# Tensor-engine ordering ahead of the dense FFN output projection in the T5 layer loop

A Trainium2 kernel in raw Bass, reviewed for correctness before it was run.

## The reference

~~~python
import numpy as np
import jax
import jax.numpy as jnp
def _softmax(x, axis=-1):
    return jax.nn.softmax(x, axis=axis)
def _gelu(x):
    return jax.nn.gelu(x, approximate=True)
def _silu(x):
    return jax.nn.silu(x)
def _sigmoid(x):
    return jax.nn.sigmoid(x)
def _layernorm(x, axis=-1, eps=1e-05):
    m = jnp.mean(x, axis=axis, keepdims=True)
    v = jnp.var(x, axis=axis, keepdims=True)
    return (x - m) / jnp.sqrt(v + eps)
def _scatter_add(tgt, idx, src, axis=0):
    return tgt.at[idx].add(src)
def _segment_sum(src, seg, n):
    return jax.ops.segment_sum(src, seg, n)
kernel_name = 'mk_gnn_ffn_d1_gnn_r32_15f210'
def setup_inputs(seed: int=0):
    np.random.seed(seed)
    _w = jnp.asarray
    def _rec_inputs():
        import jax
        import jax.numpy as jnp
        _gk = jax.random.key(seed)
        x = -0.0001538 + 1 * jax.random.normal(jax.random.fold_in(_gk, 1), (256, 768), jnp.float32)
        src = jax.random.randint(jax.random.fold_in(_gk, 2), (8192,), 0, 256, jnp.int32)
        dst = jax.random.randint(jax.random.fold_in(_gk, 3), (8192,), 0, 256, jnp.int32)
        _o = jnp.argsort(dst, stable=True)
        src = src[_o]
        dst = dst[_o]
        return (x, src, dst)
    x, src, dst = _rec_inputs()
    def _L0_gnn_setup():
        import jax, jax.numpy as jnp
        import numpy as np
        NEG_SLOPE = 0.2
        EPS = 1e-16
        N_NODES = 256
        N_EDGES = 2048
        D_IN = 768
        D_HID = 768
        H1 = 8
        H2 = 1
        def gat_layer(x, W, a_s, a_d, b, edge_index, concat):
            n = x.shape[0]
            H, C = a_s.shape
            h = (x @ W).reshape(n, H, C)
            src, dst = (edge_index[0], edge_index[1])
            alpha_s = jnp.einsum('nhc,hc->nh', h, a_s)
            alpha_d = jnp.einsum('nhc,hc->nh', h, a_d)
            e = jax.nn.leaky_relu(alpha_s[src] + alpha_d[dst], NEG_SLOPE)
            m = jax.ops.segment_max(e, dst, num_segments=n)
            e = jnp.exp(e - m[dst])
            denom = jax.ops.segment_sum(e, dst, num_segments=n)
            alpha = e / (denom[dst] + EPS)
            msg = h[src] * alpha[:, :, None]
            out = jax.ops.segment_sum(msg, dst, num_segments=n)
            out = out.reshape(n, H * C) if concat else out.mean(axis=1)
            return out + b
        key = jax.random.key(seed)
        ks = jax.random.split(key, 10)
        x = jax.random.normal(ks[0], (N_NODES, D_IN), dtype=jnp.float32)
        edge_list = jax.random.randint(ks[1], (2, N_EDGES), 0, N_NODES, dtype=jnp.int32)
        s = 0.05
        W1 = jax.random.normal(ks[2], (D_IN, H1 * D_HID), dtype=jnp.float32) * s
        a_src1 = jax.random.normal(ks[3], (H1, D_HID), dtype=jnp.float32) * s
        a_dst1 = jax.random.normal(ks[4], (H1, D_HID), dtype=jnp.float32) * s
        b1 = jnp.zeros((H1 * D_HID,), dtype=jnp.float32)
        W2 = jax.random.normal(ks[5], (H1 * D_HID, H2 * D_HID), dtype=jnp.float32) * s
        a_src2 = jax.random.normal(ks[6], (H2, D_HID), dtype=jnp.float32) * s
        a_dst2 = jax.random.normal(ks[7], (H2, D_HID), dtype=jnp.float32) * s
        b2 = jnp.zeros((H2 * D_HID,), dtype=jnp.float32)
        return {'x': x, 'W1': W1, 'a_src1': a_src1, 'a_dst1': a_dst1, 'b1': b1, 'W2': W2, 'a_src2': a_src2, 'a_dst2': a_dst2, 'b2': b2, 'edge_list': edge_list}
    _L0_gnn_all = _L0_gnn_setup()
    _L0_gnn_in = {k: v for k, v in _L0_gnn_all.items() if k in ('W1', 'a_src1', 'a_dst1', 'b1', 'W2', 'a_src2', 'a_dst2', 'b2')}
    del _L0_gnn_all
    def _L0_ffn_setup():
        import jax, jax.numpy as jnp
        import numpy as np
        B, S, D, F = (2, 512, 768, 96)
        L, H, DK = (4, 12, 64)
        E, K = (8, 2)
        NB, MAXD = (32, 128)
        MOE_LAYERS = (1, 3)
        EPS = 1e-06
        def t5_layer_norm(x, w):
            var = jnp.mean(x * x, axis=-1, keepdims=True)
            return w * x * jax.lax.rsqrt(var + EPS)
        def relative_position_bias(rel_emb, seq_len):
            ctx = jnp.arange(seq_len)[:, None]
            mem = jnp.arange(seq_len)[None, :]
            rel = mem - ctx
            nb = NB // 2
            buckets = (rel > 0).astype(jnp.int32) * nb
            n = jnp.abs(rel)
            max_exact = nb // 2
            is_small = n < max_exact
            nf = jnp.maximum(n, 1).astype(jnp.float32)
            large = max_exact + (jnp.log(nf / max_exact) / np.log(MAXD / max_exact) * (nb - max_exact)).astype(jnp.int32)
            large = jnp.minimum(large, nb - 1)
            buckets = buckets + jnp.where(is_small, n, large)
            return rel_emb[buckets].transpose(2, 0, 1)[None]
        def moe_ffn(x2d, gw, w1, w2):
            logits = x2d @ gw
            vals, idx = jax.lax.top_k(logits, K)
            gsc = jax.nn.softmax(vals, axis=-1)
            T = x2d.shape[0]
            cw = jnp.zeros((T, E), x2d.dtype).at[jnp.arange(T)[:, None], idx].add(gsc)
            def body(acc, xs):
                w1e, w2e, cwe = xs
                y = jax.nn.gelu(x2d @ w1e, approximate=False) @ w2e
                return (acc + cwe[:, None] * y, None)
            out, _ = jax.lax.scan(body, jnp.zeros_like(x2d), (w1, w2, cw.T))
            return out
        key = jax.random.key(seed)
        ks = list(jax.random.split(key, 16))
        def nrm(k, shape, scale=0.02):
            return jax.random.normal(k, shape, jnp.float32) * scale
        M = len(MOE_LAYERS)
        return {'x': nrm(ks[0], (B, S, D), 1.0), 'attn_q': nrm(ks[1], (L, D, H * DK)), 'attn_k': nrm(ks[2], (L, D, H * DK)), 'attn_v': nrm(ks[3], (L, D, H * DK)), 'attn_o': nrm(ks[4], (L, H * DK, D)), 'ffn_wi': nrm(ks[5], (L, D, F)), 'ffn_wo': nrm(ks[6], (L, F, D)), 'ln1': jnp.ones((L, D), jnp.float32), 'ln2': jnp.ones((L, D), jnp.float32), 'ln_f': jnp.ones((D,), jnp.float32), 'rel_emb': nrm(ks[7], (NB, H), 0.1), 'gate_w': nrm(ks[8], (M, D, E)), 'moe_w1': nrm(ks[9], (M, E, D, F)), 'moe_w2': nrm(ks[10], (M, E, F, D))}
    _L0_ffn_all = _L0_ffn_setup()
    _L0_ffn_in = {k: v for k, v in _L0_ffn_all.items() if k in ('attn_q', 'attn_k', 'attn_v', 'attn_o', 'ffn_wi', 'ffn_wo', 'ln1', 'ln2', 'ln_f', 'rel_emb', 'gate_w', 'moe_w1', 'moe_w2')}
    del _L0_ffn_all
    return {'x': x, 'src': src, 'dst': dst, 'L0_gnn_W1': _L0_gnn_in['W1'], 'L0_gnn_a_src1': _L0_gnn_in['a_src1'], 'L0_gnn_a_dst1': _L0_gnn_in['a_dst1'], 'L0_gnn_b1': _L0_gnn_in['b1'], 'L0_gnn_W2': _L0_gnn_in['W2'], 'L0_gnn_a_src2': _L0_gnn_in['a_src2'], 'L0_gnn_a_dst2': _L0_gnn_in['a_dst2'], 'L0_gnn_b2': _L0_gnn_in['b2'], 'L0_ffn_attn_q': _L0_ffn_in['attn_q'], 'L0_ffn_attn_k': _L0_ffn_in['attn_k'], 'L0_ffn_attn_v': _L0_ffn_in['attn_v'], 'L0_ffn_attn_o': _L0_ffn_in['attn_o'], 'L0_ffn_ffn_wi': _L0_ffn_in['ffn_wi'], 'L0_ffn_ffn_wo': _L0_ffn_in['ffn_wo'], 'L0_ffn_ln1': _L0_ffn_in['ln1'], 'L0_ffn_ln2': _L0_ffn_in['ln2'], 'L0_ffn_ln_f': _L0_ffn_in['ln_f'], 'L0_ffn_rel_emb': _L0_ffn_in['rel_emb'], 'L0_ffn_gate_w': _L0_ffn_in['gate_w'], 'L0_ffn_moe_w1': _L0_ffn_in['moe_w1'], 'L0_ffn_moe_w2': _L0_ffn_in['moe_w2']}
def reference(x, src, dst, L0_gnn_W1, L0_gnn_a_src1, L0_gnn_a_dst1, L0_gnn_b1, L0_gnn_W2, L0_gnn_a_src2, L0_gnn_a_dst2, L0_gnn_b2, L0_ffn_attn_q, L0_ffn_attn_k, L0_ffn_attn_v, L0_ffn_attn_o, L0_ffn_ffn_wi, L0_ffn_ffn_wo, L0_ffn_ln1, L0_ffn_ln2, L0_ffn_ln_f, L0_ffn_rel_emb, L0_ffn_gate_w, L0_ffn_moe_w1, L0_ffn_moe_w2):
    import jax
    import jax.numpy as jnp
    def _L0_gnn_ref(x, W1, a_src1, a_dst1, b1, W2, a_src2, a_dst2, b2, edge_list):
        import jax, jax.numpy as jnp
        import numpy as np
        NEG_SLOPE = 0.2
        EPS = 1e-16
        N_NODES = 256
        N_EDGES = 2048
        D_IN = 768
        D_HID = 768
        H1 = 8
        H2 = 1
        def gat_layer(x, W, a_s, a_d, b, edge_index, concat):
            n = x.shape[0]
            H, C = a_s.shape
            h = (x @ W).reshape(n, H, C)
            src, dst = (edge_index[0], edge_index[1])
            alpha_s = jnp.einsum('nhc,hc->nh', h, a_s)
            alpha_d = jnp.einsum('nhc,hc->nh', h, a_d)
            e = jax.nn.leaky_relu(alpha_s[src] + alpha_d[dst], NEG_SLOPE)
            m = jax.ops.segment_max(e, dst, num_segments=n)
            e = jnp.exp(e - m[dst])
            denom = jax.ops.segment_sum(e, dst, num_segments=n)
            alpha = e / (denom[dst] + EPS)
            msg = h[src] * alpha[:, :, None]
            out = jax.ops.segment_sum(msg, dst, num_segments=n)
            out = out.reshape(n, H * C) if concat else out.mean(axis=1)
            return out + b
        h = gat_layer(x, W1, a_src1, a_dst1, b1, edge_list, concat=True)
        h = jax.nn.elu(h)
        out = gat_layer(h, W2, a_src2, a_dst2, b2, edge_list, concat=True)
        return out
    def _L0_ffn_ref(x, attn_q, attn_k, attn_v, attn_o, ffn_wi, ffn_wo, ln1, ln2, ln_f, rel_emb, gate_w, moe_w1, moe_w2):
        import jax, jax.numpy as jnp
        import numpy as np
        B, S, D, F = (2, 512, 768, 96)
        L, H, DK = (4, 12, 64)
        E, K = (8, 2)
        NB, MAXD = (32, 128)
        MOE_LAYERS = (1, 3)
        EPS = 1e-06
        def t5_layer_norm(x, w):
            var = jnp.mean(x * x, axis=-1, keepdims=True)
            return w * x * jax.lax.rsqrt(var + EPS)
        def relative_position_bias(rel_emb, seq_len):
            ctx = jnp.arange(seq_len)[:, None]
            mem = jnp.arange(seq_len)[None, :]
            rel = mem - ctx
            nb = NB // 2
            buckets = (rel > 0).astype(jnp.int32) * nb
            n = jnp.abs(rel)
            max_exact = nb // 2
            is_small = n < max_exact
            nf = jnp.maximum(n, 1).astype(jnp.float32)
            large = max_exact + (jnp.log(nf / max_exact) / np.log(MAXD / max_exact) * (nb - max_exact)).astype(jnp.int32)
            large = jnp.minimum(large, nb - 1)
            buckets = buckets + jnp.where(is_small, n, large)
            return rel_emb[buckets].transpose(2, 0, 1)[None]
        def moe_ffn(x2d, gw, w1, w2):
            logits = x2d @ gw
            vals, idx = jax.lax.top_k(logits, K)
            gsc = jax.nn.softmax(vals, axis=-1)
            T = x2d.shape[0]
            cw = jnp.zeros((T, E), x2d.dtype).at[jnp.arange(T)[:, None], idx].add(gsc)
            def body(acc, xs):
                w1e, w2e, cwe = xs
                y = jax.nn.gelu(x2d @ w1e, approximate=False) @ w2e
                return (acc + cwe[:, None] * y, None)
            out, _ = jax.lax.scan(body, jnp.zeros_like(x2d), (w1, w2, cw.T))
            return out
        b, s, d = x.shape
        bias = relative_position_bias(rel_emb, s)
        h = x
        mi = 0
        for i in range(L):
            nx = t5_layer_norm(h, ln1[i])
            q = (nx @ attn_q[i]).reshape(b, s, H, DK)
            k = (nx @ attn_k[i]).reshape(b, s, H, DK)
            v = (nx @ attn_v[i]).reshape(b, s, H, DK)
            scores = jnp.einsum('bqhd,bkhd->bhqk', q, k) + bias
            attn = jax.nn.softmax(scores, axis=-1)
            ctx = jnp.einsum('bhqk,bkhd->bqhd', attn, v).reshape(b, s, H * DK)
            h = h + ctx @ attn_o[i]
            nx = t5_layer_norm(h, ln2[i])
            y = jax.nn.relu(nx @ ffn_wi[i]) @ ffn_wo[i]
            if i in MOE_LAYERS:
                y = y + moe_ffn(nx.reshape(-1, d), gate_w[mi], moe_w1[mi], moe_w2[mi]).reshape(b, s, d)
                mi += 1
            h = h + y
        return t5_layer_norm(h, ln_f)
    edge_index = jnp.stack([src, dst])
    x = x + _L0_gnn_ref(_layernorm(x, axis=-1), L0_gnn_W1, L0_gnn_a_src1, L0_gnn_a_dst1, L0_gnn_b1, L0_gnn_W2, L0_gnn_a_src2, L0_gnn_a_dst2, L0_gnn_b2, edge_index)
    x = x + _L0_ffn_ref(_layernorm(x, axis=-1)[None], L0_ffn_attn_q, L0_ffn_attn_k, L0_ffn_attn_v, L0_ffn_attn_o, L0_ffn_ffn_wi, L0_ffn_ffn_wo, L0_ffn_ln1, L0_ffn_ln2, L0_ffn_ln_f, L0_ffn_rel_emb, L0_ffn_gate_w, L0_ffn_moe_w1, L0_ffn_moe_w2)[0]
    return x
_drawn_inputs = setup_inputs
def setup_inputs(seed=0):
    import zlib
    import numpy as np
    out = dict(_drawn_inputs(seed))
    spreads = {'L0_gnn_b1': (0.0, 0.1),
     'L0_gnn_b2': (0.0, 0.1),
     'L0_ffn_ln1': (1.0, 0.2),
     'L0_ffn_ln2': (1.0, 0.6),
     'L0_ffn_ln_f': (1.0, 0.2)}
    factors = {'L0_ffn_rel_emb': 8.0, 'L0_ffn_gate_w': 2.716}
    for name, (base, spread) in spreads.items():
        noise = np.random.default_rng([zlib.crc32(name.encode()), seed]).standard_normal(out[name].shape)
        drawn = base * np.exp(spread * noise) if base else spread * noise
        out[name] = jnp.asarray(drawn.astype(out[name].dtype))
    for name, factor in factors.items():
        out[name] = (out[name] * factor).astype(out[name].dtype)
    return out
~~~

## The kernel before

This version read memory that it had not written, or went out of bounds:

~~~text
RuntimeError: Attempt to read data for sbuf tensor hid_hi (id: 11) accessed memory that's uninitialized
~~~

Parts that the change does not touch are left out, as marked.

~~~python
from contextlib import ExitStack, contextmanager
import numpy as np
import concourse.bass as bass
from concourse import mybir
F32 = mybir.dt.float32
F32R = mybir.dt.float32r
BF16 = mybir.dt.bfloat16
I32 = mybir.dt.int32
ALU = mybir.AluOpType
ACT = mybir.ActivationFunctionType
AX = mybir.AxisListType.X
P = 128
N = 256
NB = N // P
D = 768
KC = D // P
HALF = D // 2
SLAB = KC * HALF
E = 8192
EC = E // P
GH = 8
L = 4
H = 12
DK = 64
F = 96
NE = 8
NBUCKET = 32
RING = 4
GNN_SLABS = 4 * GH
PAIR_SLABS = 24
SLABS = GNN_SLABS + L // 2 * PAIR_SLABS + 2
REL = 2 * N - 1
BW = REL - P + 1
MASKED = -1e30
BIG = 3e38
FIRST_POS = (0, 10)
WI_POS = (8, 18)
WO_POS = (9, 23)
WI_WIDTH = (F, F + NE)
W1_POS, W2_POS = 19, 21
AHEAD = 2
POOL_SPLITS = ((7, 10, 11), (17, 20, 21, 22, 24, 25))
LAST_BANKS = (6, 4, 5)
EXPERT_BANK = (2, 1, 3, 0, 1, 2)
PB = 4
# ... lines 46 to 60 left out
def build(nc, x, src, dst, slabs, avec, a2, b1c, b2, ln1c, ln2c, lnf, rel, ident_in,
          iota_in, buckets_in, earlier_in, out):
    with ExitStack() as ctx:
        def sb(name, shape, dt=F32):
            return ctx.enter_context(nc.sbuf_tensor(name, shape, dt))
        def sem(name):
            return ctx.enter_context(nc.semaphore(name))
# ... lines 68 to 87 left out
        with ExitStack() as gctx:
            def gsb(name, shape, dt=F32):
                return gctx.enter_context(nc.sbuf_tensor(name, shape, dt))
# ... lines 91 to 149 left out
        bank = [ctx.enter_context(nc.psum_tensor(f"bank{b}", [P, 512], F32)) for b in range(8)]
        dist_dram = nc.dram_tensor("dist_dram", (P, H, REL), F32, kind="Internal").ap()
# ... lines 152 to 216 left out
        base_hi_ready = sem("base_hi_ready")
        base_lo_ready = sem("base_lo_ready")
        logitT_ready = sem("logitT_ready")
        logit_full = sem("logit_full")
# ... lines 221 to 572 left out
        def _(dve):
# ... lines 574 to 826 left out
            with own.loop(0, L // 2, 2 * dense + 11) as it:
                for par in range(2):
# ... lines 829 to 864 left out
                    if par == 0:
                        dve.wait_ge(base_hi_ready, ly + 1)
                        nc.vector.scalar_tensor_tensor(hid_lo[0:F, KC, :], bank[0][0:F, 0:N], 0.0,
                                                       hid_hi[0:F, KC, :].bitcast(F32), ALU.max, ALU.subtract)\
                            .then_inc(base_lo_ready, 1)
                        add_blocks(m + 2, ln1(ly + 1),
                                   [(out_part, it * 5 + 1), (out_part, it * 5 + 2), (out_part, it * 5 + 3),
# ... lines 872 to 878 left out
                    nc.vector.tensor_tensor(hid_lo[0:F, KC, :], base[0:F, :],
                                            hid_hi[0:F, KC, :].bitcast(F32), ALU.subtract)\
                        .then_inc(base_lo_ready, 1)
                    def expert_scaled(f):
                        if f % 3 < 2:
# ... lines 884 to 923 left out
        def _(pe):
# ... lines 925 to 1013 left out
            pe.wait_ge(pool_const, 1)
            for b in range(NB):
                nc.tensor.matmul(bank[2 + b][:, 0:N], zeros[:, 0:P], zeros[:, 0:N], start=True, stop=False)
            pe.wait_ge(x1_loaded, 32)
            for half in range(2):
                pe.wait_ge(nx_ready, 2 * half + 2)
                turn_half(0, half, h_nat[:, 0])
            def count_edges(c, side):
                pe.wait_ge(onehot_ready, c * 4 + (side + 1))
                for k in range(4):
                    for b in range(NB):
                        last = nc.tensor.matmul(bank[2 + b][:, 0:N], onehot[side][:, k, 1, b * P:(b + 1) * P],
                                                onehot[side][:, k, 0, :], start=False, stop=False)
                last.then_inc(onehot_used, 1)
            for c in range(EC // 16):
                features(0, 1, 0, groups=(c,), ready=lambda c: pe.wait_ge(act_lo_ready, c + 1))
                for side in range(4):
                    count_edges(c, side)
            for b in range(NB):
                last = nc.tensor.matmul(bank[2 + b][:, 0:N], zeros[:, 0:P], zeros[:, 0:N], start=False, stop=True)
            last.then_inc(count_full, 1)
            pe.wait_ge(small_loaded, 7 * 16)
            nc.tensor.matmul(bank[0][0:H, 0:REL], rel_sb[:, :], buckets[:, :], start=True, stop=True)\
                .then_inc(dist_full, 1)
            features(1, 1, 2, after_first=lambda: source_row(0), after_third=lambda: turn_weights(0))
            pe.wait_ge(dist_ready, 1)
            pe.wait_ge(count_ready, 2)
            for b in range(4):
                nc.tensor.matmul(bank[b][:, 0:HALF], zeros[:, 0:P], zeros[:, 0:HALF], start=True, stop=False)
            with pe.Fori(0, (GH - 2) // 2) as it:
                for u in range(2):
                    i = it * 2 + u
                    aggregate(i, u)
                    features(i + 2, i + 2, 0, after_first=lambda: source_row(i + 1))
                    second_features(i, i + 2, 2, between=lambda: turn_weights(i + 1))
            source_row(GH - 1, wait_y=False)
            aggregate(GH - 2, 0, LAST_BANKS)
            turn_weights(GH - 1)
            aggregate(GH - 1, 1, LAST_BANKS)
            second_features(GH - 2, GH, 0)
            second_features(GH - 1, GH, 2, last_head=True, hi=act_hi, lo=act_lo)
            source_row(GH, wait_y=False)
            turn_weights(GH)
            pe.wait_ge(gpT_ready, GH + 1)
            for g in range(4):
                half, d = divmod(g, 2)
                for s in range(NB):
                    last = nc.tensor.matmul(bank[g][:, 0:HALF], gpT[:, s, d * P:(d + 1) * P],
                                            h_nat[:, 0, s, cols(half)], start=s == 0, stop=s == NB - 1)
                last.then_inc(agg2_full, 1)
            def scores(ly, hd):
                j, b = divmod(hd, 2)
                rows = slice(b * DK, (b + 1) * DK)
                if hd >= 4:
                    pe.wait_ge(max_ready, ly * H + (hd - 3))
                for qb in range(NB):
                    last = nc.tensor.matmul(halves(hd % 4)[:, qb, :],
                                            qT[rows, j, qb * P:(qb + 1) * P], kT[rows, j, :],
                                            start=True, stop=True)
                last.then_inc(s_full, 1)
            def turn_probs(ly, hd):
                pe.wait_ge(p_ready, ly * H + (hd + 1))
                if hd >= 2:
                    pe.wait_ge(pT_ready, ly * H + (hd - 1))
                for kb in range(NB):
                    for qb in range(NB):
                        last = nc.tensor.transpose(halves(4 + hd % 2)[:, kb, qb * P:(qb + 1) * P],
                                                   prob[:, hd % PB, qb, kb * P:(kb + 1) * P], ident[:, :])
                last.then_inc(pT_full, 1)
            def context(ly, j):
                if j >= 2:
                    pe.wait_ge(ctx_lo_ready, ly * (H // 2) + (j - 1))
                for b in range(2):
                    hd = 2 * j + b
                    pe.wait_ge(pT_ready, ly * H + (hd + 1))
                    for kb in range(NB):
                        last = nc.tensor.matmul(bank[6 + j % 2][b * DK:(b + 1) * DK, 0:N],
                                                v_nat[:, kb, hd * DK:(hd + 1) * DK],
                                                probT[:, hd % 2, kb, :], start=kb == 0, stop=kb == NB - 1)
                last.then_inc(ctx_full, 1)
            def row_of_rms(value):
                pe.wait_ge(spread_ready, value)
                for b in range(NB):
                    last = nc.tensor.transpose(bank[3][:, b * P:(b + 1) * P], spread[:, b, :], ident[:, :])
                last.then_inc(row2_full, 1)
            turn_tokens(1, 0)
            with pe.Fori(0, L // 2) as it:
                for par in range(2):
                    ly = it * 2 + par
                    p0 = FIRST_POS[par]
                    m = it * 4 + (2 * par + 1)
                    early, late = range(0, 3), range(3, KC)
                    def low_part(pos):
                        pe.wait_ge(lo_ready[pos % RING], pair_round(it, pos))
                    low = lambda m_: lambda k: pe.wait_ge(act_lo_ready, m_ * KC + (k + 1))
                    low_part(p0)
                    r = p0 % RING
                    by_features(bank[0][:, 0:N], r, 0, P, ready=low(m), chunks=early)
                    turn_tokens(m, 1)
                    for n in (1, 2):
                        by_features(bank[n][:, 0:N], r, n * P, (n + 1) * P, chunks=early)
                    for n in range(3):
                        last = by_features(bank[n][:, 0:N], r, n * P, (n + 1) * P, chunks=late,
                                           ready=low(m) if n == 0 else None)
                        last.then_inc(slab_used if n == 2 else qk_part, 1)
                        if n == 0:
                            row_of_rms(it * 3 + (par + 1))
                    for n in range(3, 12):
                        half, c = divmod(n, 3)
                        if c == 0:
                            low_part(p0 + half)
                        if n == 3:
                            pe.wait_ge(rms_row_ready, it * 3 + (par + 1))
                        else:
                            pe.wait_ge(qk_ready, ly * 12 + (n - 3))
                        last = by_features(bank[n % 4][:, 0:N], (p0 + half) % RING, c * P, (c + 1) * P)
                        last.then_inc(slab_used if c == 2 else qk_part, 1)
                    for g in range(4):
                        half, tok = divmod(g, 2)
                        if tok == 0:
                            low_part(p0 + 4 + half)
                        if g == 3:
                            pe.wait_ge(qk_ready, ly * 12 + 12)
                            for hd in range(4):
                                scores(ly, hd)
                        last = by_tokens(g, (p0 + 4 + half) % RING, act_hi, act_lo, bank[4 + g][:, 0:HALF])
                        last.then_inc(slab_used if tok else v_part, 1)
                    pe.wait_ge(v_ready, ly * 4 + 2)
                    def first_of_o(c):
                        pe.wait_ge(ctx_lo_ready, ly * KC + (c + 1))
                        return by_tokens(0, (p0 + 6) % RING, hid_hi, hid_lo, bank[0][:, 0:HALF],
                                         chunks=range(c, c + 1))
                    for j in range(H // 2):
                        for hd in (2 * j, 2 * j + 1):
                            if hd == H - 3:
                                low_part(p0 + 6)
                                pe.wait_ge(max_ready, ly * H + 9)
                            if hd >= H - 3:
                                first_of_o(hd - (H - 3))
                            turn_probs(ly, hd)
                            if hd + 4 < H:
                                scores(ly, hd + 4)
                        if j == H // 2 - 1:
                            first_of_o(3)
                        if j == 0:
                            pe.wait_ge(v_ready, ly * 4 + 4)
                        context(ly, j)
                    for c in range(4, KC):
                        last = first_of_o(c)
                    last.then_inc(o_part, 1)
                    for g in range(1, 4):
                        half, tok = divmod(g, 2)
                        if g == 2:
                            low_part(p0 + 7)
                        if g == 3:
                            turn_tokens(m + 1, 0)
                        last = by_tokens(g, (p0 + 6 + half) % RING, hid_hi, hid_lo, bank[g][:, 0:HALF])
                        last.then_inc(slab_used if tok else o_part, 1)
                    low_part(WI_POS[par])
                    wi = WI_POS[par] % RING
                    width = WI_WIDTH[par]
                    by_features(bank[0][0:width, 0:N], wi, 0, width, width=width, ready=low(m + 1), chunks=early)
                    turn_tokens(m + 1, 1)
                    if par == 1:
                        low_part(W1_POS)
                        for f in range(2):
                            by_features(bank[EXPERT_BANK[f]][:, 0:N], W1_POS % RING, f * P, (f + 1) * P, chunks=early)
                    by_features(bank[0][0:width, 0:N], wi, 0, width, width=width, ready=low(m + 1), chunks=late)\
                        .then_inc(slab_used, 1)
                    if par == 1:
                        row_of_rms(it * 3 + 3)
                        for f in range(KC):
                            half, c = divmod(f, 3)
                            if f == 1:
                                pe.wait_ge(logitT_ready, it + 1)
                            if f == 2:
                                pe.wait_ge(rms_row_ready, it * 3 + 3)
                            if f == 3:
                                low_part(W1_POS + 1)
                                pe.wait_ge(base_ready, it + 1)
                            if f >= 4:
                                pe.wait_ge(scaled_ready, it * KC + 2)
                            last = by_features(bank[EXPERT_BANK[f]][:, 0:N], (W1_POS + half) % RING, c * P, (c + 1) * P,
                                               chunks=late if f < 2 else range(KC))
                            last.then_inc(slab_used if c == 2 else m_part, 1)
                            if f == 1:
                                for b in range(NB):
                                    last = nc.tensor.transpose(bank[6][:, b * NE:(b + 1) * NE],
                                                               logitT[F:F + NE, b * P:(b + 1) * P],
                                                               ident[F:F + NE, F:F + NE])
                                last.then_inc(logit_full, 1)
                            if f == 4:
                                for b in range(NB):
                                    pe.wait_ge(cwx_ready, it * 2 + (b + 1))
                                    for k in range(KC):
                                        last = nc.tensor.transpose(
                                            halves(4 + k // 2)[:, k % 2, b * P:(b + 1) * P],
                                            cwx[:, b, k * P:(k + 1) * P], ident[:, :])
                                        if b == NB - 1 and k % 2 == 1:
                                            last.then_inc(cwT_full, 1)
                    low_part(WO_POS[par])
                    if par == 1:
                        pe.wait_ge(scaled_ready, it * KC + 5)
                    wo = WO_POS[par] % RING
                    def base_out(g):
                        half, tok = divmod(g, 2)
                        ts = slice(tok * P, (tok + 1) * P)
                        return split3(bank[g][:, 0:HALF], hid_hi[0:F, KC, ts], hid_lo[0:F, KC, ts],
                                      w_hi[0:F, wo, cols(half)], w_lo[0:F, wo, cols(half)], True, par == 0)
                    if par == 0:
                        for g in range(4):
                            if g == 3:
                                turn_tokens(m + 2, 0)
                            base_out(g).then_inc(slab_used if g == 3 else out_part, 1)
                    else:
                        base_out(0)
                        base_out(1)
                        low_part(W2_POS)
                        for c in range(KC):
                            pe.wait_ge(m_lo_ready, it * KC + (c + 1))
                            for g in range(2):
                                last = by_tokens(g, W2_POS % RING, hid_hi, hid_lo, bank[g][:, 0:HALF],
                                                 start=False, chunks=range(c, c + 1))
                                if c == KC - 1:
                                    last.then_inc(slab_used if g else out_part, 1)
                        pe.wait_ge(scaled_ready, it * KC + KC)
                        base_out(2)
                        low_part(W2_POS + 1)
                        by_tokens(2, (W2_POS + 1) % RING, hid_hi, hid_lo, bank[2][:, 0:HALF], start=False)\
                            .then_inc(out_part, 1)
                        turn_tokens(m + 2, 0)
                        base_out(3)
                        by_tokens(3, (W2_POS + 1) % RING, hid_hi, hid_lo, bank[3][:, 0:HALF], start=False)\
                            .then_inc(slab_used, 2)
def kernel(x, src, dst, **w):
    import concourse.bacc as bacc
    from concourse.bass_utils import run_bass_kernel_spmd
    def columns(t, k=KC):
        t = np.asarray(t)
        return t.reshape(k, P, 2, t.shape[1] // 2).transpose(2, 1, 0, 3).reshape(2, P, -1)
    def g(name):
        return np.asarray(w[name])
    slabs = np.zeros((SLABS, P, SLAB), np.float32)
    at = 0
    def put(t):
        nonlocal at
        slabs[at:at + len(t), :t.shape[1], :t.shape[2]] = t
        at += len(t)
    W1, W2 = g("L0_gnn_W1"), g("L0_gnn_W2")
    put(columns(W1[:, :D]))
    put(columns(W1[:, D:2 * D]))
    for i in range(GH):
        if i + 2 < GH:
            put(columns(W1[:, (i + 2) * D:(i + 3) * D]))
        put(columns(W2[i * D:(i + 1) * D]))
    for ly in range(L):
        for name in "qkvo":
            put(columns(g("L0_ffn_attn_" + name)[ly]))
        wi = g("L0_ffn_ffn_wi")[ly]
        if ly % 2:
            wi = np.concatenate([wi, g("L0_ffn_gate_w")[ly // 2]], axis=1)
        put(wi.reshape(KC, P, -1).transpose(1, 0, 2).reshape(1, P, -1))
        if ly % 2:
            m = ly // 2
            put(columns(g("L0_ffn_moe_w1")[m].transpose(1, 0, 2).reshape(D, NE * F)))
            put(columns(g("L0_ffn_moe_w2")[m].reshape(NE * F, D)))
        put(g("L0_ffn_ffn_wo")[ly][None])
    far = np.abs(np.arange(-(N - 1), N))
    starts = list(range(1, 8)) + [int(np.ceil(8 * 2 ** (k / 2))) for k in range(8)]
    bucket = sum((far >= s).astype(np.int64) for s in starts) + 16 * (np.arange(-(N - 1), N) > 0)
    buckets = (np.arange(NBUCKET)[:, None] == bucket[None]).astype(np.float32)
    arrays = {
        "x": np.asarray(x), "src": np.asarray(src), "dst": np.asarray(dst), "slabs": slabs,
        "avec": np.stack([g("L0_gnn_a_src1"), g("L0_gnn_a_dst1")], axis=1),
        "a2": np.concatenate([g("L0_gnn_a_src2"), g("L0_gnn_a_dst2")]),
        "b1c": g("L0_gnn_b1").reshape(GH * KC, P).T,
        "b2": g("L0_gnn_b2"),
        "ln1c": np.concatenate([g("L0_ffn_ln1").reshape(-1), g("L0_ffn_ln_f")]).reshape(-1, P).T,
        "ln2c": g("L0_ffn_ln2").reshape(L * KC, P).T,
        "lnf": g("L0_ffn_ln_f"),
        "rel": g("L0_ffn_rel_emb"),
        "ident": np.eye(P, dtype=np.float32),
        "iota": np.arange(N, dtype=np.float32),
        "buckets": buckets,
        "earlier": np.tril(np.ones((NE, NE), np.float32), -1),
    }
    nc = bacc.Bacc("TRN2", target_bir_lowering=False, num_devices=1)
    ins, args = {}, []
    for name, a in arrays.items():
        a = np.ascontiguousarray(a)
        ins[f"in_{name}"] = a
        args.append(nc.dram_tensor(f"in_{name}", a.shape, mybir.dt.from_np(a.dtype),
                                   kind="ExternalInput").ap())
    out = nc.dram_tensor("out", (N, D), F32, kind="ExternalOutput").ap()
    build(nc, *args, out)
    return run_bass_kernel_spmd(nc, [ins], core_ids=[0]).results[0]["out"]
~~~

## The change

Each T5 layer splits the dense FFN's hidden activations into a high part and a low part in chunk `KC` of `hid_hi` and `hid_lo`, and the tensor engine multiplies both by the split `wo` weights in `base_out`. The change makes the tensor engine wait on `base_lo_ready`, once per layer, before it starts that projection. The vector engine raises this semaphore after it has seen `base_hi_ready` and written the low part. One wait therefore covers both operands, and in the even layer also the release of `bank[0]`, which the first projection group overwrites.

~~~diff
--- before.py
+++ after.py
@@ -1210,8 +1210,9 @@
                                             halves(4 + k // 2)[:, k % 2, b * P:(b + 1) * P],
                                             cwx[:, b, k * P:(k + 1) * P], ident[:, :])
                                         if b == NB - 1 and k % 2 == 1:
                                             last.then_inc(cwT_full, 1)
+                    pe.wait_ge(base_lo_ready, ly + 1)
                     low_part(WO_POS[par])
                     if par == 1:
                         pe.wait_ge(scaled_ready, it * KC + 5)
                     wo = WO_POS[par] % RING
~~~

## The check

The check is the build for the chip, then a run in the instruction-level simulator with its race detector on. The run must end, and the outputs must be finite and agree with the reference within bounds. The ways it can end:

A. it passes
B. a data race: two accesses to the same memory (SBUF, PSUM or DRAM) that nothing orders, a PSUM bank conflict among them
C. a semaphore race: a wait that different increments can meet, or an increment or clear that is not ordered with a wait and can change what the wait sees
D. deadlock or hang: instructions wait on each other for ever, whether the build finds the cycle, the simulator stops, or the run times out
E. NaN or inf turns up in an output or on the way
F. wrong values: finite, but they differ from the reference by more than the check allows
G. a read of memory that was never written or still holds another tile's data, or an access out of bounds
H. the build refuses the kernel: no space, an operand or instruction that the hardware rules do not allow, or a check of the builder such as low-precision accumulation
I. the chip stops the program with an error

## The review, before the run

**The failing read.** The tool message names `hid_hi`. In the visible tensor-engine code `hid_hi` has three kinds of reader.
- `first_of_o` and the later output groups read the context chunks behind `pe.wait_ge(ctx_lo_ready, ly * KC + (c + 1))`.
- The expert products read behind `m_lo_ready`.
- `base_out` reads `hid_hi[0:F, KC, ts]`. In the old even layer it had only `low_part(WO_POS[par])` before it, which orders weights, not activations.

At `it = 0, par = 0` chunk `KC` has had no writer yet, so this matches the message.

**Operands after the change, par 0.** The vector engine runs `dve.wait_ge(base_hi_ready, ly + 1)`, reads `bank[0]` and `hid_hi`, writes `hid_lo`, then `.then_inc(base_lo_ready, 1)`. The new wait follows that increment. The chain orders the `hid_hi` write, the `hid_lo` write and the read of `bank[0][0:F, 0:N]` before `base_out(0)` overwrites `bank[0]`. Without it that bank would also have been a hazard.

**Operands, par 1.** The `tensor_tensor` that writes `hid_lo[0:F, KC, :]` increments the same semaphore. It stands before `expert_scaled`, so `scaled_ready` already implied it if the vector engine raises that semaphore. Its own wait for `hid_hi` would be in lines not shown.

**Counts.** There is one increment per layer: par 0 at the `scalar_tensor_tensor`, par 1 at the `tensor_tensor`. The values reached are 1, 2, 3, 4 over two trips. The waits ask for `ly + 1` with `ly = it * 2 + par`, which is also 1, 2, 3, 4. The visible increments are all on the vector engine, so no other increment can satisfy the wait. This assumes the par 0 branch leaves before the second increment; its end is hidden.

**Deadlock, par 0.** `base_lo` needs `base_hi`, which needs the `wi` product. That product is issued before the wait with `.then_inc(slab_used, 1)`. `add_blocks(m + 2, ...)` needs `out_part` and comes after `base_lo` in vector order. Slabs 10 and 11 are split on the Pool engine, and slab 13 is the one that needs slab 9 freed. No visible vector step before `base_lo` needs a later tensor-engine event.

**Deadlock, par 1.** The tensor engine has already passed `scaled_ready` at `it * KC + 2` for `f >= 4`. `base_lo` is earlier than those steps in vector order, so the wait should already be met.

**Banks.**
- Par 0: banks 1 to 3 last held the attention output. `turn_tokens(m + 1, 1)` and the late `wi` chunks come after their evacuation.
- Par 1: `EXPERT_BANK` puts `f = 3` on bank 0 and `f = 4` on bank 1. `scaled_ready >= it * KC + 5` covers both before `base_out(0)` and `base_out(1)`.
- Bank 2 (`f = 5`) is covered by `it * KC + KC`. Bank 3 (`f = 2`) was scaled earlier.

**Ring and partial counts.** Slab 23 uses slot 3, which slab 19 releases at `f = 2`, before the tensor engine asks for it. `out_part` rises three times in par 0 and twice in par 1, matching `it * 5`.

**Reuse across layers.** Chunk `KC` is rewritten only after the next `wi` product, which the in-order tensor engine issues after the earlier `base_out`.

**Shapes and numerics.** No operand or arithmetic changes. `hid_hi[0:F, KC, ts]` against `w_hi[0:F, wo, cols(half)]` contracts over 96 rows. In par 0 a row scale by the RMS can pass through ReLU; in par 1 the row form is used for the experts.

**Least trusted place.** The old run stopped in the first layer, so the rest of the loop lacks run evidence: the MoE half, the second trip and the tail. The hidden par 1 wait before the `tensor_tensor` matters most, because a missing one there would be a race rather than an uninitialised read.

A 0.74, B 0.10, C 0.02, D 0.04, E 0.01, F 0.05, G 0.03, H 0.005, I 0.005

Forecast: A.

## The result

The version passed the check.

## Why

The pair of runs decides the main point. The earlier version stopped with a read of `hid_hi` that was uninitialized. This version differs by one line, `pe.wait_ge(base_lo_ready, ly + 1)`, and passes. The wait is on the tensor engine and stands ahead of `base_out`, which reads `hid_hi[0:F, KC, ts]` and `hid_lo[0:F, KC, ts]`.

**The trip that failed.** The other tensor-engine readers shown work on the context or expert chunks and sit behind `ctx_lo_ready` or `m_lo_ready`; the vector engine's even-layer read of chunk `KC` sits behind `base_hi_ready`. Chunk `KC` first gets a value in layer 0, so a never-written read of it points to trip 0, `par` 0. From layer 1 on, an early read would find the previous layer's values there. That would be stale data or a race, not unwritten memory.

**The operands.** In the even layer the vector engine runs `dve.wait_ge(base_hi_ready, ly + 1)`, then the instruction that reads `hid_hi` and writes `hid_lo`, then `.then_inc(base_lo_ready, 1)`. By its name and that read, `base_hi_ready` marks the high part as written; the instruction that raises it is left out. One wait at the end of this chain covers both halves. A wait on `base_hi_ready` alone would have left the `hid_lo` write unordered against `base_out`.

**Bank 0.** The same vector instruction reads `bank[0][0:F, 0:N]`, and `base_out(0)` writes `bank[0][:, 0:HALF]`. The wait orders the overwrite after this read too. With a wait on `base_hi_ready` only, the two engines could have met in that bank. Not run.

**Counts.** One increment per layer gives 1, 2, 3, 4. With `ly = it * 2 + par` the waits ask for 1, 2, 3, 4. Had the wait been for `ly`, layer 0 would have asked for 0 and passed at once, which restores the old fault. Not run.

**Place in the stream.** The wait stands after the `wi` product into `bank[0]`, which carries `.then_inc(slab_used, 1)`. The vector read needs that product. Put ahead of the product, the tensor engine would wait for `base_lo_ready`, while the vector engine, the holder, would wait for a hidden part that itself needs the product: a deadlock. Not run.

**The odd layer.** Here the wait is also before `base_out(0)`. `pe.wait_ge(scaled_ready, it * KC + 5)` follows it. The `tensor_tensor` with the odd layer's increment stands before `expert_scaled` is defined. If `expert_scaled` is what raises `scaled_ready`, which the printed lines do not show, the new wait asks for nothing later than the expert results already needed.

**Rewriting the chunk.** The next layer's values in chunk `KC` depend on its `wi` product. The tensor engine issues that after the earlier `base_out`, so the old operands have been used by then.

**What stays open.** The runs do not show whether the odd layer needed the new wait, since `scaled_ready` may already have covered it. The end of the even branch and the producer of `base_hi_ready` are left out. The one-increment count is read from the visible lines; the pass is consistent with it but does not print it.

## On a chip

No run on a chip is shown. By the Trainium skill's page "PSUM — Partial Sum Buffer", two engines meeting in one bank and quadrant raise an error and can return wrong data, and a semaphore update attached to the producing engine instruction is a true completion signal; `.then_inc(base_lo_ready, 1)` is attached that way. Whether every other bank handover in the loop holds under chip timing rests on the simulator's pass alone.

## The review in hindsight

The review was right. The deciding step was to sort the readers of `hid_hi` by the wait ahead of each one. That left `base_out` in the even layer with only "`low_part(WO_POS[par])` before it, which orders weights, not activations". It then checked that the new wait's single source implies the high part, the low part and the bank release, and that increments and waits both run 1 to 4.

It also traced why the wait could not deadlock: the `wi` product is issued first. It was careful to mark the end of the even branch as hidden.

One remark goes past the printed lines: that in the even layer "a row scale by the RMS can pass through ReLU" is true of a positive scale, and the printed vector instruction applies no scale, but where the kernel applies it is left out. No operand or arithmetic changed, so it did not bear on the change.

## What to carry to other kernels

When a run reports a read of unwritten memory, list every reader of that tensor with the wait ahead of it, and look for one whose waits cover only its other operand. If a fix uses one wait, check that the increment it waits on comes after the write of every operand and after the last read of the PSUM bank about to be overwritten. Count its increments against its waits over every loop trip, and check that the work the producer needs is issued before the wait.
